# Indirect row-gather schedule on the Pool queue: count of up-front gathers, rate of later gathers, and spacing of the first batch

A Trainium2 kernel in raw Bass, reviewed for correctness before it was run.

## The reference

~~~python
import numpy as np
import jax
import jax.numpy as jnp
def _softmax(x, axis=-1):
    return jax.nn.softmax(x, axis=axis)
def _gelu(x):
    return jax.nn.gelu(x, approximate=True)
def _silu(x):
    return jax.nn.silu(x)
def _sigmoid(x):
    return jax.nn.sigmoid(x)
def _layernorm(x, axis=-1, eps=1e-05):
    m = jnp.mean(x, axis=axis, keepdims=True)
    v = jnp.var(x, axis=axis, keepdims=True)
    return (x - m) / jnp.sqrt(v + eps)
def _scatter_add(tgt, idx, src, axis=0):
    return tgt.at[idx].add(src)
def _segment_sum(src, seg, n):
    return jax.ops.segment_sum(src, seg, n)
kernel_name = 'mk_gnn_preln_d1_gnn_r64_054b67'
def setup_inputs(seed: int=0):
    np.random.seed(seed)
    _w = jnp.asarray
    def _rec_inputs():
        import jax
        import jax.numpy as jnp
        _gk = jax.random.key(seed)
        x = -0.0005207 + 1.001 * jax.random.normal(jax.random.fold_in(_gk, 1), (100000, 128), jnp.float32)
        src = jax.random.randint(jax.random.fold_in(_gk, 2), (25000,), 0, 100000, jnp.int32)
        dst = jnp.minimum((100000 * jax.random.uniform(jax.random.fold_in(_gk, 3), (25000,)) ** 2.0).astype(jnp.int32), 99999)
        _o = jnp.argsort(dst, stable=True)
        src = src[_o]
        dst = dst[_o]
        edge_type_50 = jax.random.randint(jax.random.fold_in(_gk, 12), (25000,), 0, 50, jnp.int32)
        return (x, src, dst, edge_type_50)
    x, src, dst, edge_type_50 = _rec_inputs()
    def _L0_gnn_setup():
        import jax, jax.numpy as jnp
        import numpy as np
        N_ENT = 256
        N_REL = 50
        D = 128
        B = 4
        E = 4096
        key = jax.random.key(seed)
        k1, k2, k3, k4, k5, k6 = jax.random.split(key, 6)
        x = jax.random.normal(k1, (N_ENT, D), dtype=jnp.float32)
        bases = jax.random.normal(k2, (B, D, D), dtype=jnp.float32) * 0.05
        comps = jax.random.normal(k3, (N_REL, B), dtype=jnp.float32)
        alpha = jax.random.normal(k4, (N_REL, 1), dtype=jnp.float32)
        edge_index = jax.random.randint(k5, (2, E), 0, N_ENT, dtype=jnp.int64)
        edge_type = jax.random.randint(k6, (E,), 0, N_REL, dtype=jnp.int64)
        return {'x': x, 'bases': bases, 'comps': comps, 'alpha': alpha, 'edge_index': edge_index, 'edge_type': edge_type}
    _L0_gnn_all = _L0_gnn_setup()
    _L0_gnn_in = {k: v for k, v in _L0_gnn_all.items() if k in ('bases', 'comps', 'alpha')}
    del _L0_gnn_all
    return {'x': x, 'src': src, 'dst': dst, 'edge_type_50': edge_type_50, 'L0_gnn_bases': _L0_gnn_in['bases'], 'L0_gnn_comps': _L0_gnn_in['comps'], 'L0_gnn_alpha': _L0_gnn_in['alpha']}
def reference(x, src, dst, edge_type_50, L0_gnn_bases, L0_gnn_comps, L0_gnn_alpha):
    import jax
    import jax.numpy as jnp
    def _L0_gnn_ref(x, bases, comps, alpha, edge_index, edge_type):
        import jax, jax.numpy as jnp
        import numpy as np
        N_ENT = 256
        N_REL = 50
        D = 128
        B = 4
        E = 4096
        n = x.shape[0]
        row, col = (edge_index[0], edge_index[1])
        ones = jnp.ones(row.shape, x.dtype)
        deg = jax.ops.segment_sum(ones, row, num_segments=n)
        deg_inv = jnp.where(deg > 0, jax.lax.rsqrt(jnp.maximum(deg, 1.0)), 0.0)
        norm = deg_inv[row] * deg_inv[col]
        h_j = x[col]
        c_e = comps[edge_type]
        hj_b = c_e[:, :, None] * h_j[:, None, :]
        msg = jnp.einsum('ebd,bdf->ef', hj_b, bases)
        msg = msg * alpha[edge_type] * norm[:, None]
        out = jax.ops.segment_sum(msg, row, num_segments=n)
        return out
    edge_index = jnp.stack([src, dst])
    h = jnp.maximum(_layernorm(x, axis=-1), 0.0)
    x = x + _L0_gnn_ref(h, L0_gnn_bases, L0_gnn_comps, L0_gnn_alpha, edge_index, edge_type_50)
    return x
_drawn_inputs = setup_inputs
def setup_inputs(seed=0):
    import zlib
    import numpy as np
    out = dict(_drawn_inputs(seed))
    spreads = {}
    factors = {}
    for name, (base, spread) in spreads.items():
        noise = np.random.default_rng([zlib.crc32(name.encode()), seed]).standard_normal(out[name].shape)
        drawn = base * np.exp(spread * noise) if base else spread * noise
        out[name] = jnp.asarray(drawn.astype(out[name].dtype))
    for name, factor in factors.items():
        out[name] = (out[name] * factor).astype(out[name].dtype)
    return out
~~~

## The kernel before

This version passed the check below.

~~~python
from contextlib import ExitStack
import concourse.bass as bass
from concourse import mybir
ALU = mybir.AluOpType
ACT = mybir.ActivationFunctionType
F32 = mybir.dt.float32
F16 = mybir.dt.float16
BF16 = mybir.dt.bfloat16
I32 = mybir.dt.int32
I16 = mybir.dt.int16
P = 128
GROUP = 4
EPS = 1e-5
def padded_rows(nodes):
    return -(-(nodes + GROUP * P + 1) // P) * P
def build(nc, x, src, dst, edge_type, bases, comps, alpha, out):
    N, D = x.shape
    E = src.shape[0]
    R, B = comps.shape
    TILES = -(-E // P)
    GROUPS = TILES // GROUP
    HALF = TILES // 2
    W = GROUP * P
    assert D == P and TILES == GROUPS * GROUP and TILES == 2 * HALF and HALF <= P
    LAST_ROWS = E // P - HALF
    LAST_EDGES = E % P
    SPARE = N
    PAD_NODE = N + GROUP * P
    LO = 198
    CHUNKS = 4
    assert CHUNKS * P * LO > PAD_NODE
    ONE = 1024
    assert E + ONE < 0x7C00
    BANK = 512
    SPLITS = 3
    LEAD = 8
    FIRST_LOOK = 3
    NORM_GROUPS = 7
    NORM_AT = (0, 3, *range(NORM_GROUPS, GROUPS + 1, NORM_GROUPS))
    NORMS = len(NORM_AT) - 1
    BATCH = 7
    BATCHES = TILES // BATCH
    assert NORM_AT[-1] == GROUPS and NORM_AT[1] <= FIRST_LOOK and BATCHES * BATCH == TILES
    NT = NORM_GROUPS * GROUP
    TYPE_TILES = 14
    TYPE_PARTS = TILES // TYPE_TILES
    TW = TYPE_TILES * P
    EDGE_RING = 4
    HOT_RING = 6
    TYPE_RING = 4
    SAME_RING = 3 * BATCH
    PART_RING = 7
    ACC_RING = 6
    def look_until(step):
        return min(GROUPS, step + LEAD + 1, FIRST_LOOK + 2 * (step + 1))
    def looks_at(step, j):
        a, b = (GROUP * look_until(s) for s in (step - 1, step))
        return list(range(a + (b - a) * j // GROUP, a + (b - a) * (j + 1) // GROUP))
    SUM_STEP, SUM_RATE = 3, 5
    HIST_GATHERS, FIRST_GATHERS = 56, 128
    def gathers_until(t):
        return min(TILES, FIRST_GATHERS + t // 2)
    def sums_until(step):
        return min(TILES, GROUP * max(0, step), max(0, step - SUM_STEP + 1) * SUM_RATE)
    def same_until(step):
        return min(TILES, max(0, (step - SUM_STEP + 2) * SUM_RATE + BATCH), sums_until(step + 1) + BATCH)
    STATS_BEFORE = 14
    def types_before(g):
        return min(TYPE_PARTS, max(0, g + 1))
    def stats_until(step):
        return min(STATS_BEFORE + 2 * (step + 1), gathers_until(sums_until(step - 1)) // GROUP)
    def sums_at(step, j):
        a, b = sums_until(step - 1), sums_until(step)
        return list(range(a + (b - a) * j // GROUP, a + (b - a) * (j + 1) // GROUP))
    COPIES = 50
    COPY_ROWS = N // COPIES
    COPY_RING = 2
    assert COPIES * COPY_ROWS == N and COPIES % COPY_RING == 0
    rows16_dram = nc.dram_tensor("edge_rows", (3, TILES * P), F16, kind="Internal").ap()
    src32_dram = nc.dram_tensor("src_rows", (TILES * P,), I32, kind="Internal").ap()
    with ExitStack() as ctx:
        def sb(name, shape, dt=F32):
            return ctx.enter_context(nc.sbuf_tensor(name, shape, dt))
        def sem(name):
            return ctx.enter_context(nc.semaphore(name))
        rows = sb("rows", [P, TILES * D])
        hot_words = (CHUNKS * P + LO) // 2
        early = CHUNKS * P + 16 * P + 2 * P + HOT_RING * hot_words + TYPE_RING * TW // 2 + TW
        EARLY_TILE = TILES - -(-early // D)
        at = [EARLY_TILE * D]
        def part(size, dt=F32):
            a = rows[:, at[0]:at[0] + size]
            at[0] += size
            return a if dt == F32 else a.bitcast(dt)
        iota_i = part(CHUNKS * P, I32)
        table_i = part(6 * P, I32)[0:HALF, :].rearrange("t (k p) -> t k p", p=P)
        table_f = part(4 * P)[0:HALF, :].rearrange("t (k p) -> t k p", p=P)
        table_hi = part(4 * P, I32)[0:HALF, :].rearrange("t (k p) -> t k p", p=P)
        table_row = part(3 * P, F16)[0:HALF, :].rearrange("t (k p) -> t k p", p=P)
        hots = part(HOT_RING * hot_words, F16).rearrange("p (b n) -> p b n", b=HOT_RING)
        type_row = part(TYPE_RING * TW // 2, F16).rearrange("p (b e) -> p b e", b=TYPE_RING)
        type_hot = part(TW, BF16).rearrange("p (b e) -> p b e", b=2)
        assert at[0] <= TILES * D
        def row(t):
            return rows[:, t * D:(t + 1) * D]
        dst_i = sb("dst_i", [P, TILES], I32)
        src_f = sb("src_f", [P, TILES])
        dst_f = sb("dst_f", [P, TILES])
        split_i = sb("split_i", [P, 2, TILES], I32)
        src_hi = sb("src_hi", [P, TILES])
        dst_hi = sb("dst_hi", [P, TILES])
        lo = sb("lo", [P, 2, TILES])
        iota_h = sb("iota_h", [P, CHUNKS * P], F16)
        ident = sb("ident", [P, P])
        later = sb("later", [P, 2 * P])
        chunk_i = sb("chunk_i", [P, CHUNKS], I32)
        chunk_id = sb("chunk_id", [P, CHUNKS])
        spare_i = sb("spare_i", [P, GROUP], I32)
        spare = sb("spare", [P, TILES])
        src_less_spare = sb("src_less_spare", [P, TILES])
        comps_sb = sb("comps_sb", [R, B])
        alpha_sb = sb("alpha_sb", [R, 1])
        comps_rest = sb("comps_rest", [R, B])
        comps_split = sb("comps_split", [R, SPLITS * B], BF16)
        coef_parts = sb("coef_parts", [P, TILES, SPLITS * B])
        coef_sum = sb("coef_sum", [P, NT, B])
        coef = sb("coef", [P, TILES, B])
        bases_sb = sb("bases_sb", [D, B, D])
        table_bits = sb("table_bits", [P, CHUNKS * LO], I16)
        table = table_bits[:].bitcast(F16)
        edge_row = sb("edge_row", [P, EDGE_RING, 2, W], F16)
        turned_hot = sb("turned_hot", [P, 2, CHUNKS, 2 * W], F16)
        masked = sb("masked", [P, 4, LO])
        picked = sb("picked", [P, 2, TILES])
        picked_bits = sb("picked_bits", [P, 2, NT], F16)
        degree = sb("degree", [P, 2, NT])
        has_degree = sb("has_degree", [P, NT])
        variance = sb("variance", [P, NT])
        norm_in = sb("norm_in", [P, 2, NT])
        norm_root = sb("norm_root", [P, NT])
        norm = sb("norm", [P, 2, NT])
        scratch = sb("scratch", [P, 2, GROUP, D])
        row_sum = sb("row_sum", [P, TILES])
        less_mean = sb("less_mean", [P, TILES])
        squares = sb("squares", [P, TILES])
        h = sb("h", [P, 2, GROUP, D])
        h_turned = sb("h_turned", [P, 2, GROUP, P])
        part_sum = sb("part_sum", [P, PART_RING, D])
        src_row = sb("src_row", [P, 2, (BATCH + 1) * P], I32)
        same = sb("same", [P, SAME_RING, 2 * P])
        copies = sb("copies", [P, TILES])
        kept = sb("kept", [P, 2, BATCH])
        is_last = sb("is_last", [P, 2, BATCH])
        carried = sb("carried", [P, 2, BATCH])
        sum_scale = sb("sum_scale", [P, TILES])
        scatter_idx = sb("scatter_idx", [P, TILES], I32)
        acc = sb("acc", [P, ACC_RING, D])
        pst = ctx.enter_context(nc.psum_tensor("pst", [P, 8, BANK], F32))
        LOOK, TURNED, SUMS, PRODUCT = 0, 2, 3, 4
        HIST = PRODUCT
        padded = sem("padded")
        tables_loaded = sem("tables_loaded")
        weights_loaded = sem("weights_loaded")
        spare_filled = sem("spare_filled")
        copied = [sem(f"copied{b}") for b in range(COPY_RING)]
        iota_ready = sem("iota_ready")
        ident_cleared = sem("ident_cleared")
        ident_ready = sem("ident_ready")
        dve_step = sem("dve_step")
        table_float = sem("table_float")
        table_turned = sem("table_turned")
        row_table_ready = sem("row_table_ready")
        rows_stored = sem("rows_stored")
        idx_ready = sem("idx_ready")
        type_row_loaded = [sem(f"type_row_loaded{b}") for b in range(TYPE_RING)]
        edge_row_loaded = [sem(f"edge_row_loaded{r}") for r in range(EDGE_RING)]
        src_row_loaded = [sem(f"src_row_loaded{b}") for b in range(2)]
        hot_ready = sem("hot_ready")
        hot_used = sem("hot_used")
        split_ready = sem("split_ready")
        type_hot_ready = sem("type_hot_ready")
        coef_ps = sem("coef_ps")
        coef_kept = sem("coef_kept")
        table_ready = sem("table_ready")
        turned_hot_ready = sem("turned_hot_ready")
        look_ps = sem("look_ps")
        picked_ready = sem("picked_ready")
        row_gathered = [sem(f"row_gathered{g}") for g in range(GROUPS)]
        row_summed = sem("row_summed")
        mean_ready = sem("mean_ready")
        row_squared = sem("row_squared")
        root_in = sem("root_in")
        root_done = sem("root_done")
        norm_ready = sem("norm_ready")
        h_ready = sem("h_ready")
        h_turned_ps = sem("h_turned_ps")
        h_turned_ready = sem("h_turned_ready")
        product_ready = sem("product_ready")
        first_part = sem("first_part")
        second_part = sem("second_part")
        third_part = sem("third_part")
        message_ready = sem("message_ready")
        same_ready = sem("same_ready")
        scatter_ready = sem("scatter_ready")
        sums_ps = sem("sums_ps")
        acc_ready = sem("acc_ready")
        scattered = [sem(f"scattered{b}") for b in range(2)]
        def load_types(engine, i):
            if i >= TYPE_RING:
                engine.wait_ge(type_hot_ready, i - TYPE_RING + 1)
            engine.dma_start(type_row[0:R, i % TYPE_RING, :],
                             rows16_dram[2, i * TW:(i + 1) * TW].rearrange("(o e) -> o e", o=1)
                             .to_broadcast([R, TW])).then_inc(type_row_loaded[i % TYPE_RING], 16)
        def load_edge_row(engine, g):
            if g >= EDGE_RING:
                engine.wait_ge(turned_hot_ready, g - EDGE_RING + 1)
            engine.dma_start(edge_row[:, g % EDGE_RING, :, :],
                             rows16_dram[0:2, g * W:(g + 1) * W].rearrange("(o k) e -> o k e", o=1)
                             .to_broadcast([P, 2, W])).then_inc(edge_row_loaded[g % EDGE_RING], 16)
        def load_src_row(engine, i):
            if i >= 2:
                engine.wait_ge(same_ready, BATCH * (i - 1))
            n = min(BATCH + 1, TILES - i * BATCH) * P
            engine.dma_start(src_row[:, i % 2, 0:n],
                             src32_dram[i * BATCH * P:i * BATCH * P + n].rearrange("(o e) -> o e", o=1)
                             .to_broadcast([P, n])).then_inc(src_row_loaded[i % 2], 16)
        block = ctx.enter_context(nc.Block())
        @block.sync
        def _(sp):
            def load_table(slot, array):
                sp.dma_start(table_i[:, slot, :], array[0:HALF * P].rearrange("(t p) -> t p", p=P)) \
                    .then_inc(tables_loaded, 16)
                full = (HALF + LAST_ROWS) * P
                sp.dma_start(table_i[0:LAST_ROWS, slot + 1, :],
                             array[HALF * P:full].rearrange("(t p) -> t p", p=P)).then_inc(tables_loaded, 16)
                sp.dma_start(table_i[LAST_ROWS:LAST_ROWS + 1, slot + 1, 0:LAST_EDGES],
                             array[full:E].rearrange("(t p) -> t p", t=1)).then_inc(tables_loaded, 16)
            sp.wait_ge(padded, 3)
            load_table(0, dst)
            load_table(2, src)
            load_table(4, edge_type)
            sp.dma_start(comps_sb[:], comps).then_inc(weights_loaded, 16)
            sp.dma_start(alpha_sb[:], alpha).then_inc(weights_loaded, 16)
            sp.dma_start(bases_sb[:], bases.rearrange("b d f -> d b f")).then_inc(weights_loaded, 16)
            extra = out.shape[0] - N
            sp.dma_start(out[N:N + extra, :], x[0:extra, :]).then_inc(spare_filled, 16)
            def copy(i):
                if i >= COPY_RING:
                    sp.wait_ge(copied[i % COPY_RING], 16 * (i // COPY_RING))
                a = i * COPY_ROWS
                flat_out, flat_x = (y[a:a + COPY_ROWS, :].rearrange("r d -> (r d)") for y in (out, x))
                sp.dma_start(flat_out.rearrange("(q e) -> q e", q=32), flat_x.rearrange("(q e) -> q e", q=32)) \
                    .then_inc(copied[i % COPY_RING], 16)
            copy(0)
            sp.wait_ge(row_table_ready, 2)
            for k in range(3):
                sp.dma_start(rows16_dram[k, :].rearrange("(h t p) -> t h p", h=2, p=P),
                             table_row[:, 2 * k:2 * k + 2, :]).then_inc(rows_stored, 16)
            sp.dma_start(src32_dram.rearrange("(h t p) -> t h p", h=2, p=P), table_i[:, 2:4, :]) \
                .then_inc(rows_stored, 16)
            sp.wait_ge(rows_stored, 16 * 4)
            for i in range(TYPE_RING):
                load_types(sp, i)
            for g in range(EDGE_RING):
                load_edge_row(sp, g)
            for i in range(2):
                load_src_row(sp, i)
            for i in range(1, COPIES):
                copy(i)
            sp.wait_ge(spare_filled, 16)
            for b in range(COPY_RING):
                sp.wait_ge(copied[b], 16 * (COPIES // COPY_RING))
            for b in range(2):
                sp.wait_ge(scattered[b], 16 * HALF)
        @block.gpsimd
        def _(pool):
            pool.iota(iota_i[:], [[1, CHUNKS * P]], base=0, channel_multiplier=0).then_inc(iota_ready, 1)
            pool.iota(chunk_i[:], [[P, CHUNKS]], base=0, channel_multiplier=1).then_inc(iota_ready, 1)
            pool.iota(spare_i[:], [[P, GROUP]], base=SPARE, channel_multiplier=1).then_inc(iota_ready, 1)
            pool.memset(ident[:], 0.0).then_inc(ident_cleared, 1)
            pool.memset(later[:, 0:P], 1.0).then_inc(ident_cleared, 1)
            pool.memset(later[:, P:2 * P], 1.0 / ONE).then_inc(ident_ready, 1)
            pool.wait_ge(ident_cleared, 2)
            pool.affine_select(out=ident[:], in_=ident[:], compare_op=ALU.not_equal, fill=1.0, base=0,
                               pattern=[[-1, P]], channel_multiplier=1).then_inc(ident_ready, 1)
            pool.affine_select(out=later[:, 0:P], in_=later[:, 0:P], compare_op=ALU.is_ge, fill=0.0, base=0,
                               pattern=[[1, P]], channel_multiplier=-1).then_inc(ident_ready, 1)
            def pace(t):
                if 0 < t < HIST_GATHERS:
                    pool.wait_ge(hot_used, t * TILES // HIST_GATHERS)
            def gather(t):
                g = t // GROUP
                pace(t)
                if t == EARLY_TILE:
                    pool.wait_ge(hot_used, TILES)
                    pool.wait_ge(coef_ps, TYPE_PARTS)
                    pool.wait_ge(rows_stored, 16 * 4)
                pool.indirect_dma_start(row(t), None, x,
                                        bass.IndirectOffsetOnAxis(ap=dst_i[:, t:t + 1], axis=0)) \
                    .then_inc(row_gathered[g], 16)
            pool.wait_ge(idx_ready, 1)
            for t in range(FIRST_GATHERS):
                gather(t)
            gathered = FIRST_GATHERS
            pool.wait_ge(spare_filled, 16)
            for b in range(COPY_RING):
                pool.wait_ge(copied[b], 16 * (COPIES // COPY_RING))
            for t in range(TILES):
                for u in range(gathered, gathers_until(t)):
                    gather(u)
                gathered = gathers_until(t)
                if t % BATCH == 0:
                    pool.wait_ge(scatter_ready, t // BATCH + 1)
                if t >= 2:
                    pool.wait_ge(scattered[t % 2], 16 * (t // 2))
                pool.wait_ge(acc_ready, t + 1)
                pool.indirect_dma_start(out, bass.IndirectOffsetOnAxis(ap=scatter_idx[:, t:t + 1], axis=0),
                                        acc[:, t % ACC_RING, :], None, compute_op=ALU.add) \
                    .then_inc(scattered[t % 2], 16)
        @block.vector
        def _(dve):
            steps = [0]
            def step(ins):
                steps[0] += 1
                ins.then_inc(dve_step, 1)
                dve.wait_ge(dve_step, steps[0])
            dve.memset(table_i[:, 1, :], 0).then_inc(padded, 1)
            dve.memset(table_i[:, 3, :], PAD_NODE).then_inc(padded, 1)
            dve.memset(table_i[:, 5, :], 0).then_inc(padded, 1)
            dve.wait_ge(iota_ready, 3)
            dve.tensor_copy(iota_h[:], iota_i[:])
            dve.tensor_copy(chunk_id[:], chunk_i[:])
            step(dve.tensor_copy(spare[:].rearrange("p (q j) -> p q j", j=GROUP),
                                 spare_i[:].rearrange("p (q j) -> p q j", q=1).to_broadcast([P, GROUPS, GROUP])))
            hi_scale, hi_bias = 1.0 / LO, 0.5 / LO - 0.5
            dve.wait_ge(tables_loaded, 16 * 9)
            step(dve.tensor_copy(table_f[:], table_i[:, 0:4, :]))
            dve.nop().then_inc(table_float, 1)
            step(dve.tensor_scalar(table_hi[:], table_f[:], hi_scale, hi_bias, ALU.mult, ALU.add))
            dve.tensor_copy(table_row[:, 0:4, :], table_hi[:]).then_inc(row_table_ready, 1)
            dve.tensor_copy(table_row[:, 4:6, :], table_i[:, 4:6, :]).then_inc(row_table_ready, 1)
            dve.wait_ge(table_turned, 1)
            turned = pst[:, LOOK, 0:4 * HALF].rearrange("p (k t) -> p k t", k=4)
            dve.tensor_copy(dst_i[:].rearrange("p (k t) -> p k t", k=2), turned[:, 0:2, :]).then_inc(idx_ready, 1)
            dve.tensor_copy(dst_f[:].rearrange("p (k t) -> p k t", k=2), turned[:, 0:2, :])
            step(dve.tensor_copy(src_f[:].rearrange("p (k t) -> p k t", k=2), turned[:, 2:4, :]))
            dve.tensor_scalar(split_i[:, 0, :], dst_f[:], hi_scale, hi_bias, ALU.mult, ALU.add)
            step(dve.tensor_scalar(split_i[:, 1, :], src_f[:], hi_scale, hi_bias, ALU.mult, ALU.add))
            dve.tensor_copy(dst_hi[:], split_i[:, 0, :])
            step(dve.tensor_copy(src_hi[:], split_i[:, 1, :]))
            dve.scalar_tensor_tensor(out=lo[:, 0, :], in0=dst_hi[:], scalar=-float(LO), in1=dst_f[:],
                                     op0=ALU.mult, op1=ALU.add)
            dve.tensor_tensor(src_less_spare[:], src_f[:], spare[:], ALU.subtract)
            step(dve.scalar_tensor_tensor(out=lo[:, 1, :], in0=src_hi[:], scalar=-float(LO), in1=src_f[:],
                                          op0=ALU.mult, op1=ALU.add))
            dve.wait_ge(weights_loaded, 16 * 3)
            step(dve.tensor_scalar(comps_rest[:], comps_sb[:], alpha_sb[:, 0:1], None, ALU.mult))
            for k in range(SPLITS):
                part_k = comps_split[:, k * B:(k + 1) * B]
                step(dve.tensor_copy(part_k, comps_rest[:]))
                if k < SPLITS - 1:
                    step(dve.tensor_tensor(comps_rest[:], comps_rest[:], part_k, ALU.subtract))
            dve.nop().then_inc(split_ready, 1)
            def type_hots(i):
                dve.wait_ge(type_row_loaded[i % TYPE_RING], 16 * (i // TYPE_RING + 1))
                if i >= 2:
                    dve.wait_ge(coef_ps, i - 1)
                dve.tensor_scalar(type_hot[0:R, i % 2, :], type_row[0:R, i % TYPE_RING, :], chunk_id[0:R, 0:1], None,
                                  ALU.is_equal).then_inc(type_hot_ready, 1)
            for t in range(TILES):
                if t >= HOT_RING:
                    dve.wait_ge(hot_used, t - HOT_RING + 1)
                b = t % HOT_RING
                dve.tensor_scalar(hots[:, b, 0:CHUNKS * P], iota_h[:], src_hi[:, t:t + 1], None, ALU.is_equal)
                dve.tensor_scalar(hots[:, b, CHUNKS * P:], iota_h[:, 0:LO], lo[:, 1, t:t + 1], None,
                                  ALU.is_equal).then_inc(hot_ready, 1)
                if t % TYPE_TILES == TYPE_TILES - 1:
                    type_hots(t // TYPE_TILES)
            dve.wait_ge(hot_used, TILES)
            for c in range(CHUNKS):
                dve.tensor_scalar(table_bits[:, c * LO:(c + 1) * LO], pst[:, HIST + c, 0:LO], float(ONE), None,
                                  ALU.add).then_inc(table_ready, 1)
            def turned_hots(g):
                dve.wait_ge(edge_row_loaded[g % EDGE_RING], 16 * (g // EDGE_RING + 1))
                if g >= 2:
                    dve.wait_ge(look_ps, GROUP * (g - 1))
                hi = edge_row[:, g % EDGE_RING, :, :].rearrange("p k e -> p (k e)")
                for c in range(CHUNKS):
                    last = dve.tensor_scalar(turned_hot[:, g % 2, c, :], hi, chunk_id[:, c:c + 1], None, ALU.is_equal)
                last.then_inc(turned_hot_ready, 1)
            def pick(t):
                dve.wait_ge(look_ps, t + 1)
                for k in range(2):
                    last = dve.scalar_tensor_tensor(out=masked[:, 2 * (t % 2) + k, :], in0=iota_h[:, 0:LO],
                                                    scalar=lo[:, k, t:t + 1],
                                                    in1=pst[:, LOOK + t % 2, k * LO:(k + 1) * LO],
                                                    op0=ALU.is_equal, op1=ALU.mult, accum_out=picked[:, k, t:t + 1])
                last.then_inc(picked_ready, 1)
            def norms_in(n):
                t = slice(NORM_AT[n] * GROUP, NORM_AT[n + 1] * GROUP)
                u = slice(0, t.stop - t.start)
                bits = picked_bits[:].bitcast(I16)
                dve.wait_ge(picked_ready, t.stop)
                dve.wait_ge(row_squared, NORM_AT[n + 1])
                dve.tensor_scalar(variance[:, u], squares[:, t], 1.0 / D, EPS, ALU.mult, ALU.add)
                step(dve.tensor_copy(picked_bits[:, :, u], picked[:, :, t]))
                dve.tensor_scalar(has_degree[:, u], bits[:, 0, u], float(ONE), 1.0, ALU.subtract, ALU.min)
                step(dve.tensor_scalar(degree[:, :, u], bits[:, :, u], float(ONE), 1.0, ALU.subtract, ALU.max))
                step(dve.tensor_tensor(norm_in[:, 0, u], degree[:, 0, u], degree[:, 1, u], ALU.mult))
                dve.tensor_tensor(norm_in[:, 1, u], norm_in[:, 0, u], variance[:, u], ALU.mult).then_inc(root_in, 1)
            def norms_out(n):
                t = slice(NORM_AT[n] * GROUP, NORM_AT[n + 1] * GROUP)
                u = slice(0, t.stop - t.start)
                parts = coef_parts[:, t, :]
                if n == 0:
                    dve.wait_ge(coef_kept, TYPE_PARTS)
                step(dve.tensor_tensor(coef_sum[:, u, :], parts[:, :, 0:B], parts[:, :, B:2 * B], ALU.add))
                step(dve.tensor_tensor(coef_sum[:, u, :], coef_sum[:, u, :], parts[:, :, 2 * B:3 * B], ALU.add))
                dve.wait_ge(root_done, n + 1)
                step(dve.reciprocal(norm[:, 0, u], norm_root[:, u]))
                step(dve.tensor_tensor(norm[:, 1, u], norm[:, 0, u], has_degree[:, u], ALU.mult))
                dve.tensor_tensor(coef[:, t, :], coef_sum[:, u, :],
                                  norm[:, 1, u].rearrange("p (t o) -> p t o", o=1).to_broadcast([P, u.stop, B]),
                                  ALU.mult).then_inc(norm_ready, 1)
            def combine(pair):
                def add(t, term, before, after, to):
                    dve.wait_ge(before, t + 1)
                    dve.scalar_tensor_tensor(out=to, in0=pst[:, PRODUCT + t % 4, term * D:(term + 1) * D],
                                             scalar=coef[:, t, term:term + 1], in1=part_sum[:, t % PART_RING, :],
                                             op0=ALU.mult, op1=ALU.add).then_inc(after, 1)
                for t in pair:
                    add(t, 1, first_part, second_part, part_sum[:, t % PART_RING, :])
                for t in pair:
                    add(t, 2, second_part, third_part, part_sum[:, t % PART_RING, :])
                for t in pair:
                    add(t, 3, third_part, message_ready, row(t))
            def same_src(t):
                i, j = t // BATCH, t % BATCH
                b = i % 2
                if j == 0:
                    dve.wait_ge(src_row_loaded[b], 16 * (i // 2 + 1))
                if t >= SAME_RING:
                    dve.wait_ge(sums_ps, t - SAME_RING + 2)
                w = 2 * P if t + 1 < TILES else P
                dve.scalar_tensor_tensor(out=same[:, t % SAME_RING, 0:w], in0=src_row[:, b, j * P:j * P + w],
                                         scalar=src_f[:, t:t + 1], in1=later[:, 0:w], op0=ALU.is_equal,
                                         op1=ALU.mult, accum_out=copies[:, t:t + 1]).then_inc(same_ready, 1)
                if j == BATCH - 1:
                    scatter_small(i)
            def scatter_small(i):
                b = i % 2
                t = slice(i * BATCH, (i + 1) * BATCH)
                dve.wait_ge(same_ready, (i + 1) * BATCH)
                dve.scalar_tensor_tensor(out=kept[:, b, :], in0=copies[:, t], scalar=1.0, in1=src_less_spare[:, t],
                                         op0=ALU.is_equal, op1=ALU.mult)
                dve.tensor_scalar(is_last[:, b, :], copies[:, t], 1.5, None, ALU.is_lt)
                step(dve.tensor_scalar(carried[:, b, :], copies[:, t], 1.0, float(ONE - 1), ALU.is_gt, ALU.mult))
                dve.tensor_tensor(scatter_idx[:, t], kept[:, b, :], spare[:, t], ALU.add)
                dve.scalar_tensor_tensor(out=sum_scale[:, t], in0=carried[:, b, :], scalar=1.0, in1=is_last[:, b, :],
                                         op0=ALU.add, op1=ALU.mult).then_inc(scatter_ready, 1)
            hots_done, norms_started, norms_ended = 0, 0, 0
            for g in range(FIRST_LOOK):
                while hots_done < min(g + 2, GROUPS):
                    turned_hots(hots_done)
                    hots_done += 1
                for j in range(GROUP):
                    pick(g * GROUP + j)
            norms_in(norms_started)
            norms_started += 1
            norms_out(norms_ended)
            norms_ended += 1
            for k in range(GROUPS):
                for pair in range(0, GROUP, 2):
                    combine(range(k * GROUP + pair, k * GROUP + pair + 2))
                    for j in (pair, pair + 1):
                        for t in looks_at(k, j):
                            pick(t)
                            looked = t + 1
                    if pair == 0:
                        while hots_done < min(GROUPS, looked // GROUP + 2, look_until(k) + 1):
                            turned_hots(hots_done)
                            hots_done += 1
                        if norms_ended < norms_started:
                            norms_out(norms_ended)
                            norms_ended += 1
                    a, b = same_until(k - 1), same_until(k)
                    for t in range(a + (b - a) * pair // GROUP, a + (b - a) * (pair + 2) // GROUP):
                        same_src(t)
                if norms_started < NORMS and look_until(k) >= NORM_AT[norms_started + 1]:
                    norms_in(norms_started)
                    norms_started += 1
            for t in range(same_until(GROUPS - 1), TILES):
                same_src(t)
        @block.scalar
        def _(act):
            def stats(g):
                act.wait_ge(row_gathered[g], 16 * GROUP)
                for j in range(GROUP):
                    t = g * GROUP + j
                    last = act.activation(scratch[:, 0, j, :], row(t), ACT.Copy, accum_out=row_sum[:, t:t + 1])
                last.then_inc(row_summed, 1)
                act.wait_ge(row_summed, g + 1)
                t = slice(g * GROUP, (g + 1) * GROUP)
                act.activation(less_mean[:, t], row_sum[:, t], ACT.Copy, scale=-1.0 / D).then_inc(mean_ready, 1)
                act.wait_ge(mean_ready, g + 1)
                for j in range(GROUP):
                    t = g * GROUP + j
                    last = act.activation(scratch[:, 1, j, :], row(t), ACT.Square, bias=less_mean[:, t:t + 1],
                                          accum_out=squares[:, t:t + 1])
                last.then_inc(row_squared, 1)
            def keep_coef(i):
                act.wait_ge(coef_ps, i + 1)
                n = SPLITS * B
                act.activation(coef_parts[:, i * TYPE_TILES:(i + 1) * TYPE_TILES, :].rearrange("p t b -> p (t b)"),
                               pst[:, TURNED + i % 2, 0:TYPE_TILES * n], ACT.Copy).then_inc(coef_kept, 1)
            def root(n):
                act.wait_ge(root_in, n + 1)
                u = slice(0, (NORM_AT[n + 1] - NORM_AT[n]) * GROUP)
                act.activation(norm_root[:, u], norm_in[:, 1, u], ACT.Sqrt).then_inc(root_done, 1)
            def relu(g):
                if g >= 2:
                    act.wait_ge(h_turned_ps, g - 1)
                else:
                    act.wait_ge(row_squared, g + 1)
                for j in range(GROUP):
                    t = g * GROUP + j
                    last = act.activation(h[:, g % 2, j, :], row(t), ACT.Relu, bias=less_mean[:, t:t + 1])
                last.then_inc(h_ready, 1)
            def keep_turned(g):
                act.wait_ge(h_turned_ps, g + 1)
                if g >= 2:
                    act.wait_ge(product_ready, GROUP * (g - 1))
                act.activation(h_turned[:, g % 2, :, :].rearrange("p t e -> p (t e)"), pst[:, TURNED, :], ACT.Copy) \
                    .then_inc(h_turned_ready, 1)
            def first(t):
                if t % GROUP == 0 and t // GROUP in NORM_AT:
                    act.wait_ge(norm_ready, NORM_AT.index(t // GROUP) + 1)
                act.wait_ge(product_ready, t + 1)
                if t >= PART_RING:
                    act.wait_ge(message_ready, t - PART_RING + 1)
                act.activation(part_sum[:, t % PART_RING, :], pst[:, PRODUCT + t % 4, 0:D], ACT.Copy,
                               scale=coef[:, t, 0:1]).then_inc(first_part, 1)
            def keep_sum(t):
                if t % BATCH == 0:
                    act.wait_ge(scatter_ready, t // BATCH + 1)
                act.wait_ge(sums_ps, t + 1)
                if t >= ACC_RING:
                    u = t - ACC_RING
                    act.wait_ge(scattered[u % 2], 16 * (u // 2 + 1))
                act.activation(acc[:, t % ACC_RING, :], pst[:, SUMS, 0:D], ACT.Copy, scale=sum_scale[:, t:t + 1]) \
                    .then_inc(acc_ready, 1)
            for g in range(STATS_BEFORE):
                for i in range(types_before(g - 1), types_before(g)):
                    keep_coef(i)
                    if i + TYPE_RING < TYPE_PARTS:
                        load_types(act, i + TYPE_RING)
                stats(g)
            batch, edge, rooted = 2, EDGE_RING, 1
            root(0)
            relu(0)
            relu(1)
            keep_turned(0)
            done_stats = STATS_BEFORE
            for k in range(GROUPS):
                while edge < min(GROUPS, look_until(k) + 1):
                    load_edge_row(act, edge)
                    edge += 1
                while batch < BATCHES and (batch - 1) * BATCH <= same_until(k - 1):
                    load_src_row(act, batch)
                    batch += 1
                for j in range(GROUP):
                    first(k * GROUP + j)
                    for t in sums_at(k, j):
                        keep_sum(t)
                    if j == 0 and k + 1 < GROUPS:
                        keep_turned(k + 1)
                        if rooted < NORMS and look_until(k - 1) >= NORM_AT[rooted + 1]:
                            root(rooted)
                            rooted += 1
                    if j == 1 and k + 2 < GROUPS:
                        relu(k + 2)
                for g in range(done_stats, stats_until(k)):
                    stats(g)
                done_stats = stats_until(k)
            for t in range(sums_until(GROUPS - 1), TILES):
                keep_sum(t)
        @block.tensor
        def _(pe):
            pe.wait_ge(ident_ready, 3)
            pe.wait_ge(table_float, 1)
            for k in range(4):
                last = pe.transpose(pst[:, LOOK, k * HALF:(k + 1) * HALF], table_f[:, k, :], ident[0:HALF, 0:HALF])
            last.then_inc(table_turned, 1)
            def turn_types(i):
                if i == 0:
                    pe.wait_ge(split_ready, 1)
                pe.wait_ge(type_hot_ready, i + 1)
                if i >= 2:
                    pe.wait_ge(coef_kept, i - 1)
                n = SPLITS * B
                for j in range(TYPE_TILES):
                    last = pe.matmul(pst[:, TURNED + i % 2, j * n:(j + 1) * n], type_hot[0:R, i % 2, j * P:(j + 1) * P],
                                     comps_split[:], start=True, stop=True)
                last.then_inc(coef_ps, 1)
            for t in range(TILES):
                b = t % HOT_RING
                pe.wait_ge(hot_ready, t + 1)
                for c in range(CHUNKS):
                    last = pe.matmul(pst[:, HIST + c, 0:LO], hots[:, b, c * P:(c + 1) * P], hots[:, b, CHUNKS * P:],
                                     start=(t == 0), stop=(t == TILES - 1))
                last.then_inc(hot_used, 1)
                if t % TYPE_TILES == TYPE_TILES - 1:
                    turn_types(t // TYPE_TILES)
            def look(t):
                g, j = t // GROUP, t % GROUP
                if j == 0:
                    pe.wait_ge(turned_hot_ready, g + 1)
                if t >= 2:
                    pe.wait_ge(picked_ready, t - 1)
                for k in range(2):
                    for c in range(CHUNKS):
                        last = pe.matmul(pst[:, LOOK + t % 2, k * LO:(k + 1) * LO],
                                         turned_hot[:, g % 2, c, k * W + j * P:k * W + (j + 1) * P],
                                         table[:, c * LO:(c + 1) * LO], start=(c == 0), stop=(c == CHUNKS - 1))
                last.then_inc(look_ps, 1)
            def turn(g):
                pe.wait_ge(h_ready, g + 1)
                if g >= 1:
                    pe.wait_ge(h_turned_ready, g)
                for j in range(GROUP):
                    last = pe.transpose(pst[:, TURNED, j * P:(j + 1) * P], h[:, g % 2, j, :], ident[:])
                last.then_inc(h_turned_ps, 1)
            def multiply(t):
                g, j = t // GROUP, t % GROUP
                if j == 0:
                    pe.wait_ge(h_turned_ready, g + 1)
                if t >= 4:
                    pe.wait_ge(message_ready, t - 3)
                pe.matmul(pst[:, PRODUCT + t % 4, :], h_turned[:, g % 2, j, :], bases_sb[:].rearrange("d b f -> d (b f)"),
                          start=True, stop=True).then_inc(product_ready, 1)
            def add_same(t):
                pe.wait_ge(same_ready, t + 1)
                pe.wait_ge(message_ready, t + 1)
                if t >= 1:
                    pe.wait_ge(acc_ready, t)
                last = pe.matmul(pst[:, SUMS, 0:D], same[:, t % SAME_RING, 0:P], row(t), start=True, stop=(t == 0))
                if t >= 1:
                    last = pe.matmul(pst[:, SUMS, 0:D], same[:, (t - 1) % SAME_RING, P:2 * P],
                                     acc[:, (t - 1) % ACC_RING, :], start=False, stop=True)
                last.then_inc(sums_ps, 1)
            pe.wait_ge(table_ready, CHUNKS)
            for t in range(FIRST_LOOK * GROUP):
                look(t)
            pe.wait_ge(coef_kept, TYPE_PARTS)
            pe.wait_ge(weights_loaded, 16 * 3)
            turn(0)
            for k in range(GROUPS):
                if k + 1 < GROUPS:
                    turn(k + 1)
                for j in range(GROUP):
                    multiply(k * GROUP + j)
                    todo = sums_at(k, j)
                    for t in todo[:1]:
                        add_same(t)
                    for t in looks_at(k, j):
                        look(t)
                    for t in todo[1:]:
                        add_same(t)
            for t in range(sums_until(GROUPS - 1), TILES):
                add_same(t)
_INS = ['x', 'src', 'dst', 'edge_type_50', 'L0_gnn_bases', 'L0_gnn_comps', 'L0_gnn_alpha']
def kernel(**inputs):
    import numpy as _np
    import concourse.bacc as _bacc
    from concourse import mybir as _mybir
    from concourse.bass_utils import run_bass_kernel_spmd as _run
    nc = _bacc.Bacc("TRN2", target_bir_lowering=False, num_devices=1)
    arrays, args = {}, []
    for name in _INS:
        a = _np.ascontiguousarray(inputs[name])
        arrays[f"in_{name}_dram"] = a
        args.append(nc.dram_tensor(f"in_{name}_dram", a.shape, _mybir.dt.from_np(a.dtype), kind="ExternalInput").ap())
    nodes, width = inputs["x"].shape
    args.append(nc.dram_tensor("out_dram", (padded_rows(nodes), width), _mybir.dt.float32,
                               kind="ExternalOutput").ap())
    build(nc, *args)
    r = _run(nc, [arrays], core_ids=[0])
    return r.results[0]["out_dram"][:nodes]
~~~

## The change

The change spreads the indirect gathers of `x` rows more evenly on the Pool queue. Fewer tiles are gathered before the scatter phase (116 instead of 128), and the rest follow at three per five scatters instead of one per two. Gathers from tile 56 up to `FIRST_GATHERS`, which used to go out back to back, are spaced by two small Pool memsets of a `beat` tile, each waited on through a new semaphore. The numbers computed are meant to stay the same.

~~~diff
--- before.py
+++ after.py
@@ -56,11 +56,11 @@
     def looks_at(step, j):
         a, b = (GROUP * look_until(s) for s in (step - 1, step))
         return list(range(a + (b - a) * j // GROUP, a + (b - a) * (j + 1) // GROUP))
     SUM_STEP, SUM_RATE = 3, 5
-    HIST_GATHERS, FIRST_GATHERS = 56, 128
+    HIST_GATHERS, FIRST_GATHERS = 56, 116
     def gathers_until(t):
-        return min(TILES, FIRST_GATHERS + t // 2)
+        return min(TILES, FIRST_GATHERS + 3 * t // 5)
     def sums_until(step):
         return min(TILES, GROUP * max(0, step), max(0, step - SUM_STEP + 1) * SUM_RATE)
     def same_until(step):
         return min(TILES, max(0, (step - SUM_STEP + 2) * SUM_RATE + BATCH), sums_until(step + 1) + BATCH)
@@ -154,8 +154,9 @@
         carried = sb("carried", [P, 2, BATCH])
         sum_scale = sb("sum_scale", [P, TILES])
         scatter_idx = sb("scatter_idx", [P, TILES], I32)
         acc = sb("acc", [P, ACC_RING, D])
+        beat = sb("beat", [P, 40])
         pst = ctx.enter_context(nc.psum_tensor("pst", [P, 8, BANK], F32))
         LOOK, TURNED, SUMS, PRODUCT = 0, 2, 3, 4
         HIST = PRODUCT
         padded = sem("padded")
@@ -171,8 +172,9 @@
         table_turned = sem("table_turned")
         row_table_ready = sem("row_table_ready")
         rows_stored = sem("rows_stored")
         idx_ready = sem("idx_ready")
+        beat_ended = sem("beat_ended")
         type_row_loaded = [sem(f"type_row_loaded{b}") for b in range(TYPE_RING)]
         edge_row_loaded = [sem(f"edge_row_loaded{r}") for r in range(EDGE_RING)]
         src_row_loaded = [sem(f"src_row_loaded{b}") for b in range(2)]
         hot_ready = sem("hot_ready")
@@ -284,11 +286,17 @@
             pool.affine_select(out=ident[:], in_=ident[:], compare_op=ALU.not_equal, fill=1.0, base=0,
                                pattern=[[-1, P]], channel_multiplier=1).then_inc(ident_ready, 1)
             pool.affine_select(out=later[:, 0:P], in_=later[:, 0:P], compare_op=ALU.is_ge, fill=0.0, base=0,
                                pattern=[[1, P]], channel_multiplier=-1).then_inc(ident_ready, 1)
+            beats = [0]
             def pace(t):
                 if 0 < t < HIST_GATHERS:
                     pool.wait_ge(hot_used, t * TILES // HIST_GATHERS)
+                elif HIST_GATHERS <= t < FIRST_GATHERS:
+                    for _ in range(2):
+                        beats[0] += 1
+                        pool.memset(beat[:], 0.0).then_inc(beat_ended, 1)
+                        pool.wait_ge(beat_ended, beats[0])
             def gather(t):
                 g = t // GROUP
                 pace(t)
                 if t == EARLY_TILE:
~~~

## The check

The check is the build for the chip, then a run in the instruction-level simulator with its race detector on. The run must end, and the outputs must be finite and agree with the reference within bounds. The ways it can end:

A. it passes
B. a data race: two accesses to the same memory (SBUF, PSUM or DRAM) that nothing orders, a PSUM bank conflict among them
C. a semaphore race: a wait that different increments can meet, or an increment or clear that is not ordered with a wait and can change what the wait sees
D. deadlock or hang: instructions wait on each other for ever, whether the build finds the cycle, the simulator stops, or the run times out
E. NaN or inf turns up in an output or on the way
F. wrong values: finite, but they differ from the reference by more than the check allows
G. a read of memory that was never written or still holds another tile's data, or an access out of bounds
H. the build refuses the kernel: no space, an operand or instruction that the hardware rules do not allow, or a check of the builder such as low-precision accumulation
I. the chip stops the program with an error

## The review, before the run

Sizes: E = 25000 gives TILES = 196, GROUPS = 49 and HALF = 98.

**Scratch overlay under late row tiles (highest risk).** Tiles from `EARLY_TILE` on share bytes with `iota_i`, the tables, `hots`, `type_row` and `type_hot`.
- early = 512 + 2048 + 256 + 2130 + 3584 + 1792 = 10322 words, or 81 tiles, so EARLY_TILE = 115.
- The guard `if t == EARLY_TILE:` waits on `hot_used`, `coef_ps` and `rows_stored`. It runs only when `gather(115)` is called.
- `range(FIRST_GATHERS)` now ends at 115, so the guard still runs in the first loop, by a margin of one tile. Later gathers follow it in Pool program order. Safe.

**New semaphore.** `beat_ended` is incremented only by the Pool memset.
- Tiles 56..115 give 60 × 2 = 120 beats. Each is followed by `pool.wait_ge(beat_ended, beats[0])`, so one increment is outstanding at a time and no other increment can meet the wait.
- The wait also orders consecutive writes of `beat`. Nothing reads `beat`, as nothing reads `scratch`.
- t = 0 takes neither branch of `pace`. Tiles from 116 on take none.
- - The kernel holds about 105 semaphores, below the 256 on the core, of which some are reserved.

**Gathers against statistics (deadlock).** `stats_until` and the Pool loop use the same `gathers_until`.
- At ACT step k, the needed gathers are issued by Pool iteration s = `sums_until(k-1)`, before its own `acc_ready` wait.
- Earlier iterations need only `keep_sum` up to s-1, which ACT issued by step k-1. There is no cycle.
- With s = 0 the bound is 116 // 4 = 29 groups, all in the first loop.

**relu(k+2) at step k.** For g >= 2 it has no wait on `row_squared`, so stats(k+2) must come earlier in ACT order. That requires `stats_until(k-1)` >= k+3.
- The first bound, 14 + 2k, always suffices.
- The gather bound is 29 or more, which covers k <= 26.
- At k = 27, s = 100 gives 176 gathers, or 44 groups.
- At k = 46, s = 176 reaches the cap of 196, or 49 groups, and 49 are needed. Safe.

**norms_in against row_squared.** DVE asks for 21, 28, 35, 42 and 49 groups at the ends of steps 12, 19, 26, 33 and 40.
- ACT supplies 21 at step 3 and 28 at step 6.
- 35 groups need s >= 40, which is step 11.
- 42 need s >= 87, which is step 23.
- 49 need s >= 134, which is step 35.
- All come well before `root` waits on `root_in` one step later.

**Coverage.** `gathers_until` never falls and reaches 196 at t = 134. Every group therefore gets four gathers, and each `row_gathered[g]` reaches 64, the value `stats` waits for. A partly gathered group is excluded by `// GROUP`. `stats_until(0)` = 16, so `done_stats` does not go backwards from 14.

**Histogram pacing.** The branch for t < 56 is unchanged, and stats(0..13) still need only tiles 0..55. `gather(115)` needs `coef_ps` = 14, and reaching that needs no later gather.

**DRAM.** Gathers read `x` and scatter-adds write `out`, so a new interleaving conflicts with nothing. The scatter waits `scattered[t % 2]`, index tiles, `acc` ring and PSUM banks are untouched. Fewer gathers go out in a burst, so Pool-queue pressure does not rise.

**Race on row(t).** DVE overwrites it with the message. The Square read by ACT is ordered by `row_squared` in `norms_in`, and the relu read through `h_ready`, the transposes and the product. This is unchanged.

**SBUF space (least trusted).** The named tiles sum to 212212 bytes per partition before the change.
- Rounding each to 32 bytes gives about 212640. `beat` adds 160, for 212800.
- By the Trainium skill's SBUF page, 224 KiB less 16 KiB of DMA scratch leaves 212992.
- That leaves about 190 bytes. A few small builder constants would still fit, but the margin is thin.

**Numerics and dtypes.** No arithmetic changes. The fp32 memset on Pool into SBUF is legal and matches the existing `ident` memset.

Chances: A 92%, B 1%, C 1%, D 2%, E 0.5%, F 0.5%, G 0.5%, H 2%, I 0.5%.

Forecast: A.

## The result

The version passed the check. It also gave the right result on a Trainium2 chip.

## An earlier try

An earlier version of this change failed with a data race:

~~~text
RaceCondition: Single-core race (core 0)
WRITE(beat) without proper synchronization with prior op WRITE(beat) which is Pool instruction #70, but this WRITE is only synchronized with Pool instructions through #13.
Prior Instruction I-422 :  PL Memset out=[dt.float32@beat_set:[[40, 128], [1, 40]]] mode=Const constant=0 
Current Instruction I-423 :  PL Memset out=[dt.float32@beat_set:[[40, 128], [1, 40]]] mode=Const constant=0 
~~~

From that version to this one:

~~~diff
--- before.py
+++ after.py
@@ -173,6 +173,7 @@
         row_table_ready = sem("row_table_ready")
         rows_stored = sem("rows_stored")
         idx_ready = sem("idx_ready")
+        beat_ended = sem("beat_ended")
         type_row_loaded = [sem(f"type_row_loaded{b}") for b in range(TYPE_RING)]
         edge_row_loaded = [sem(f"edge_row_loaded{r}") for r in range(EDGE_RING)]
         src_row_loaded = [sem(f"src_row_loaded{b}") for b in range(2)]
@@ -286,12 +287,15 @@
                                pattern=[[-1, P]], channel_multiplier=1).then_inc(ident_ready, 1)
             pool.affine_select(out=later[:, 0:P], in_=later[:, 0:P], compare_op=ALU.is_ge, fill=0.0, base=0,
                                pattern=[[1, P]], channel_multiplier=-1).then_inc(ident_ready, 1)
+            beats = [0]
             def pace(t):
                 if 0 < t < HIST_GATHERS:
                     pool.wait_ge(hot_used, t * TILES // HIST_GATHERS)
                 elif HIST_GATHERS <= t < FIRST_GATHERS:
-                    for _ in range(3):
-                        pool.memset(beat[:], 0.0)
+                    for _ in range(2):
+                        beats[0] += 1
+                        pool.memset(beat[:], 0.0).then_inc(beat_ended, 1)
+                        pool.wait_ge(beat_ended, beats[0])
             def gather(t):
                 g = t // GROUP
                 pace(t)
~~~

## Which parts matter

Each of these was run through the same check:

- the change without its part at lines 60 to 62 (from `HIST_GATHERS, FIRST_GATHERS = 56, 128`) of the kernel before: passed the check
- the change without its part at lines 291 to 291 (from `def gather(t):`) of the kernel before: passed the check

## Why

The beat is the only new memory traffic, and an earlier try decides its ordering. That version ran three bare `pool.memset(beat[:], 0.0)` per tile, and the detector reported `WRITE(beat) without proper synchronization with prior op WRITE(beat)`. Both instructions were `PL Memset`, so sharing one queue did not count as ordering.

The shipped loop adds `.then_inc(beat_ended, 1)` and `pool.wait_ge(beat_ended, beats[0])`.
- Tiles 56 to 115 give 60 × 2 = 120 increments, and beat n is followed by a wait for n. Each write is therefore finished before the next one issues.
- No other instruction increments `beat_ended`, so no stray increment can meet a wait.
- The counter must keep rising across tiles, which is why it sits in `beats = [0]` outside `pace`. A fixed `wait_ge(beat_ended, 1)` would be met for good after the first beat and would leave later writes unordered, as in the earlier try (not run).

The run without the gather-count part paces tiles 56 to 127, which is 144 beats, and passed. The run without the part before `def gather(t):` has no pacing beats and passed. Neither part is needed for the other to pass this check.

The new counts stay free of deadlock because Pool and ACT read one function, and ACT reads it at a count of sums it has already kept. In ACT order at step k, the `keep_sum` calls up to `sums_until(k)` come first, then `stats(g)`, then the `keep_sum` calls of later steps. Pool iteration t issues `range(gathered, gathers_until(t))` first and then waits at `pool.wait_ge(acc_ready, t + 1)`.

`stats_until(k)` is capped by `gathers_until(sums_until(step - 1)) // GROUP`. With s = `sums_until(k-1)`, Pool iteration s issues all those gathers before its own `acc_ready` wait. From ACT, the iterations before it need only sums kept by step k-1.

If a slower rate were written into the Pool loop alone, ACT could wait at `stats(g)` for a gather that Pool issues only after the `acc_ready` wait of iteration `sums_until(k)` or a later one. The `keep_sum` that meets that wait comes later in ACT order than that `stats(g)`, so neither would move (not run).

`relu(g)` has no `row_squared` wait for g >= 2, so `stats` must precede it in ACT order. The bound 14 + 2k exceeds k + 3 at every step. The gather bound gives 44 groups at k = 27 where 30 are needed, and 49 at k = 46 where 49 are needed.

`norms_in` asks for 49 groups at the end of step 40. They need s >= 134, which ACT has at step 35.

The early scratch lies within the room of the last 81 row tiles. The guard `if t == EARLY_TILE:` is inside `gather`, so tile 115 meets it whichever loop calls it. Later tiles follow in Pool program order.

Space is settled by the build, which accepted `beat` at 160 bytes per partition.

The evidence does not show whether the new schedule is faster, how long a beat lasts, or whether the unordered memsets would do harm on a chip.

## On a chip

This version also gave the right result on a Trainium2 chip, so what stays open is timing: nothing shown measures the spacing of the gathers. The Trainium skill's SBUF page says GpSimd and VectorE share a port pair that a Vector instruction in a 2-port mode locks for its whole length, so the real length of a beat may depend on what VectorE runs beside it.

## The review in hindsight

The forecast of A was right. Two steps decided it. The first counted "60 × 2 = 120 beats" and found that the wait after each one "also orders consecutive writes of `beat`". That is the ordering the earlier try lacked, so the review closed B at the place where B had occurred. The second noted that "`stats_until` and the Pool loop use the same `gathers_until`" and then worked out when 35, 42 and 49 groups become available.

One remark could mislead. The review says the guard "still runs in the first loop, by a margin of one tile", which is true, but safety does not hang on that margin. The guard is inside `gather(t)`, which the later loop calls too, so a smaller `FIRST_GATHERS` would still meet it at tile 115.

The place it trusted least, SBUF space, was a fair doubt that the build settled.

## What to carry to other kernels

When filler instructions are added to pace an engine, treat their scratch tile as real memory. The race detector rejected two writes of one unread tile from the same Pool queue until each write signalled a semaphore and was waited on with a rising count. When a schedule's rates change, check that the issuing engine and the waiting engine take their counts from the same function, and recompute the tightest trips with numbers.
